# A change to a kernel

A Trainium2 kernel in raw Bass. Each change is traced through the code before it is run; then its result is given, and at the end why.

## The inputs

From the reference program:

~~~python
kernel_name = 'mk_seq_preln_d1_jaxref_r8_5135a7'
~~~

The reference program's inputs, by name, type and shape:

~~~text
L0_attn_x: float32 [32, 256, 128]
L0_attn_Wq: float32 [128, 1024]
L0_attn_bq: float32 [1024]
L0_attn_Wk: float32 [128, 1024]
L0_attn_bk: float32 [1024]
L0_attn_Wv: float32 [128, 1024]
L0_attn_bv: float32 [1024]
L0_attn_Wo: float32 [1024, 128]
L0_attn_bo: float32 [128]
L0_ffn_w_gate: float32 [352, 128]
L0_ffn_w_up: float32 [352, 128]
L0_ffn_w_down: float32 [128, 352]
~~~

## The kernel

This version passes the check below. Lines that stand in the diff are not repeated here, as marked.

~~~python
from contextlib import ExitStack
import numpy as np
import concourse.bass as bass
from concourse import mybir
P = 128
EPS = 1e-5
BLOCK = 16
MAXQ = 6.0
FLOOR = 1e-12
TIES_DOWN = 1.0 - 2.0**-22
C0 = float(341 * 2**14)
C2_ROOT = float(np.sqrt(2.0**22 / 6.0))
HEAD_DIM = 64
ALU = mybir.AluOpType
ACT = mybir.ActivationFunctionType
F32 = mybir.dt.float32
F32R = mybir.dt.float32r
BF16 = mybir.dt.bfloat16
AX_X = mybir.AxisListType.X
def preln_block(nc, x, Wq, bq, Wk, bk, Wv, bv, Wo, bo, w_gate, w_up, w_down, out):
    NB, L, D = x.shape
    HD = Wq.shape[1]
    F = w_gate.shape[0]
    T = L // P
    NP = HD // P
    H = HD // HEAD_DIM
    NC = H // 4
    assert D == P and T == 2 and F <= 3 * P and F % BLOCK == 0 and NB % 2 == 0
    XW = T * D
    HW = T * F
    TAIL = F - P
    GT = (F + P - 1) // P
# ... lines 33 to 39 stand in the diff
    out_v = out.rearrange("b (p t) d -> b p (t d)", t=T)
    with ExitStack() as ctx:
        def sb(name, shape, dt=F32):
            return ctx.enter_context(nc.sbuf_tensor(name, shape, dt))
        def ps(name):
            return ctx.enter_context(nc.psum_tensor(name, [P, 512], F32))
        def sem(name):
# ... lines 47 to 57 stand in the diff
        bo_row = sb("bo_row", [P, D])
        ffn_in = sb("ffn_in", [P, WN])
        ffn_y = sb("ffn_y", [P, WN])
        ffn_sq = sb("ffn_sq", [P, WN], BF16)
        ffn_u = sb("ffn_u", [P, WN])
        ffn_q = sb("ffn_q", [P, WN])
        ffn_tail = sb("ffn_tail", [P, P])
        ffn_sc = sb("ffn_sc", [P, 4, WN // BLOCK])
        w_hi = [sb(f"w{n}_hi", [P, F], F32R) for n in "gu"]
        w_lo = [sb(f"w{n}_lo", [P, F], F32R) for n in "gu"]
        wd_T = sb("wd_T", [P, 3, D])
        x_all = sb("x_all", [P, NB * XW])
        half = sb("half", [P, T])
        eps = sb("eps", [P, T])
        minus = sb("minus", [P, T])
        stat1 = sb("stat1", [P, T, 6])
        mv1 = sb("mv1", [P, T, 2])
        var1 = sb("var1", [P, T])
        rstd1 = sb("rstd1", [P, T])
        shift1 = sb("shift1", [P, 2, T])
        xa = [sb(f"xa{s}", [P, T, D]) for s in range(2)]
        xa_T = [sb(f"xa_T{s}", [P, XW]) for s in range(2)]
        G_hi = sb("G_hi", [P, D], F32R)
        G_lo = sb("G_lo", [P, D], F32R)
        GB = sb("GB", [P, NC, 512])
        M_sb = sb("M_sb", [P, D])
        stat2 = sb("stat2", [P, T, 6])
        mv2 = sb("mv2", [P, T, 2])
        var2 = sb("var2", [P, T])
        rstd2 = sb("rstd2", [P, T])
        shift2 = sb("shift2", [P, 2, T])
        xn = sb("xn", [P, XW])
        xsc = sb("xsc", [P, 4, XW // BLOCK])
        xy = sb("xy", [P, XW])
        xsq = sb("xsq", [P, XW], BF16)
        xu = sb("xu", [P, XW])
        xq = sb("xq", [P, XW])
        xz = sb("xz", [P, XW])
        xz_hi = sb("xz_hi", [P, XW], F32R)
        xz_lo = sb("xz_lo", [P, XW], F32R)
        silu = sb("silu", [P, T, F])
        h = sb("h", [P, HW])
        hsc = sb("hsc", [P, 4, HW // BLOCK])
        hy = sb("hy", [P, HW])
        hsq = sb("hsq", [P, HW], BF16)
        hu = sb("hu", [P, HW])
        hq = sb("hq", [P, HW])
        hz = sb("hz", [P, HW])
        hz_T = sb("hz_T", [P, T, 3 * P])
        ps_gb = [ps("ps_gb0"), ps("ps_gb1")]
        ps_x = ps("ps_x")
        ps_m = ps("ps_m")
        ps_gate = ps("ps_gate")
        ps_up = ps("ps_up")
# ... lines 112 to 121 stand in the diff
        s_wlo, s_ones, s_bo0, s_pad = sem("ffn_lo_ready"), sem("ones_set"), sem("bo_zeroed"), sem("ffn_rows_zeroed")
        s_st1, s_mv1, s_var1, s_rs1, s_sh1, s_xa = (sem("stat1_ready"), sem("mv1_ready"), sem("var1_ready"),
                                                    sem("rstd1_ready"), sem("shift1_ready"), sem("xa_ready"))
        s_gram, s_ghi, s_glo, s_xaT = sem("gram_psum"), sem("G_hi_ready"), sem("G_lo_ready"), sem("xa_T_ready")
        s_gbp, s_gbs, s_mp, s_ms = sem("GB_psum"), sem("GB_ready"), sem("M_psum"), sem("M_ready")
        s_o, s_x1 = sem("O_psum"), sem("x1_ready")
        s_st2, s_mv2, s_var2, s_rs2, s_sh2, s_xn = (sem("stat2_ready"), sem("mv2_ready"), sem("var2_ready"),
                                                    sem("rstd2_ready"), sem("shift2_ready"), sem("xn_ready"))
        s_xq, s_xy, s_xsq, s_xz = sem("x_quant_step"), sem("xy_ready"), sem("xsq_ready"), sem("xz_ready")
        s_zTp, s_zhi, s_zlo = sem("xz_T_psum"), sem("xz_hi_ready"), sem("xz_lo_ready")
        s_gu, s_silu, s_h = sem("gate_up_psum"), sem("silu_ready"), sem("h_ready")
        s_hq, s_hy, s_hsq, s_hz = sem("h_quant_step"), sem("hy_ready"), sem("hsq_ready"), sem("hz_ready")
        s_hTp, s_hT, s_dn = sem("hz_T_psum"), sem("hz_T_ready"), sem("down_psum")
        s_out, s_stored = sem("out_ready"), sem("out_stored")
        def after(eng, s, n, per=1, k=None):
            if isinstance(n, int) and n < 0:
                return
            eng.wait_ge(s, n * per + (per if k is None else k))
        def have(n):
            return not isinstance(n, int) or 0 <= n < NB
        def blocks(ap):
            return ap.rearrange("p (n b) -> p n b", b=BLOCK)
        def per_block(ap, width):
            return ap.unsqueeze(2).to_broadcast([P, width // BLOCK, BLOCK])
        def seq(b, at=0, width=XW):
            return x_all[:, bass.ds(b * XW + at, width)]
        def pipeline(eng, body):
            for i in range(DEPTH):
                body(i, i % 2)
            with eng.Fori(DEPTH, NB - 2, 2) as i:
                body(i, 0)
                body(i + 1, 1)
            for i in range(NB - 2, NB + DEPTH):
                body(i, i % 2)
        block = ctx.enter_context(nc.Block())
# ... lines 157 to 167 stand in the diff
            def step(i, s):
                b = i - DEPTH
                if have(b):
                    after(sp, s_out, b)
                    sp.dma_start(out_v[b], seq(b)).then_inc(s_stored, 16)
            pipeline(sp, step)
# ... lines 174 to 179 stand in the diff
            nc.gpsimd.memset(half[:, :], -0.5).then_inc(s_zero, 1)
            nc.gpsimd.memset(eps[:, :], EPS).then_inc(s_zero, 1)
            nc.gpsimd.memset(minus[:, :], -1.0).then_inc(s_zero, 1)
            for s in range(2):
                nc.gpsimd.memset(xa[s][:, :, D - 1:D], 1.0).then_inc(s_ones, 1)
            pool.wait_ge(s_eye0, 1)
            nc.gpsimd.affine_select(out=ident[:, :], in_=ident[:, :], compare_op=ALU.not_equal, fill=1.0, base=0,
                                    pattern=[[-1, P]], channel_multiplier=1).then_inc(s_eye, 1)
            pool.wait_ge(s_zero, 4)
            def rstd(b, mv, var, rs, shift, s_mv, s_var, s_rs, s_sh):
                after(pool, s_mv, b, T)
                nc.gpsimd.tensor_tensor(var[:, :], mv[:, :, 1], eps[:, :], ALU.add).then_inc(s_var, 1)
                nc.gpsimd.tensor_tensor(shift[:, 0, :], mv[:, :, 0], minus[:, :], ALU.mult).then_inc(s_var, 1)
                after(pool, s_var, b, 2)
                nc.gpsimd.tensor_tensor(rs[:, :], var[:, :], half[:, :], ALU.pow).then_inc(s_rs, 1)
                after(pool, s_rs, b)
                nc.gpsimd.tensor_tensor(shift[:, 1, :], shift[:, 0, :], rs[:, :], ALU.mult).then_inc(s_sh, 1)
            rstd(0, mv1, var1, rstd1, shift1, s_mv1, s_var1, s_rs1, s_sh1)
            def step(i, s):
                if have(i - 1):
                    rstd(i - 1, mv2, var2, rstd2, shift2, s_mv2, s_var2, s_rs2, s_sh2)
                if have(i + 1):
                    rstd(i + 1, mv1, var1, rstd1, shift1, s_mv1, s_var1, s_rs1, s_sh1)
# ... lines 203 to 244 stand in the diff
            def silu_of(b, t):
                after(act, s_gu, b, 2 * T, 2 * t + 1)
# ... lines 247 to 252 stand in the diff
                if have(V):
                    after(act, s_hy, V)
                    nc.scalar.activation(hsq[:, :], hy[:, :], ACT.Square, scale=C2_ROOT).then_inc(s_hsq, 1)
                if have(i):
                    after(act, s_glo, i)
                    nc.scalar.copy(xa_T[s][:, :], ps_x[:, X_T]).then_inc(s_xaT, 1)
                    gb_copy(i, 0)
                    gb_copy(i, 1)
                if have(U):
                    after(act, s_zTp, U)
                    nc.scalar.copy(xz_hi[:, :], ps_x[:, X_T]).then_inc(s_zhi, 1)
                if have(i):
                    gb_copy(i, 2)
                if have(X):
                    after(act, s_sh2, X)
                if have(U):
                    silu_of(U, 0)
                if have(X):
                    ln_apply(lambda t: seq(X, t * D, D), lambda t: xn[:, t * D:(t + 1) * D], rstd2, shift2, s_xn)
                if have(i):
                    gb_copy(i, 3)
                if have(i + 1):
                    after(act, s_sh1, i + 1)
                if have(U):
                    silu_of(U, 1)
                if have(i + 1):
                    ln1_apply(i + 1, 1 - s)
                if have(X):
                    after(act, s_xy, X)
                    nc.scalar.activation(xsq[:, :], xy[:, :], ACT.Square, scale=C2_ROOT).then_inc(s_xsq, 1)
                if have(V):
# ... lines 284 to 289 stand in the diff
            def ln_stats(b, stat, s_st):
                for t in range(T):
                    nc.vector.bn_stats(stat[:, t, :], seq(b, t * D, D)).then_inc(s_st, 1)
            def ln_aggr(stat, mv, s_mv):
                for t in range(T):
                    nc.vector.bn_aggr(mv[:, t, :], stat[:, t, :]).then_inc(s_mv, 1)
            def q_max(sc, src, s_q):
                nc.vector.tensor_reduce(sc[:, 0, :], blocks(src), AX_X, ALU.max,
                                        apply_absolute_value=True).then_inc(s_q, 1)
            def q_scale(sc, s_q, b):
                after(dve, s_q, b, 5, 1)
                nc.vector.tensor_scalar(sc[:, 1, :], sc[:, 0, :], 1.0 / MAXQ, FLOOR, ALU.mult, ALU.max).then_inc(s_q, 1)
            def q_recip(sc, s_q, b):
                after(dve, s_q, b, 5, 2)
                nc.vector.reciprocal(sc[:, 2, :], sc[:, 1, :]).then_inc(s_q, 1)
            def q_div(sc, src, y, width, s_q, s_y, b):
                after(dve, s_q, b, 5, 3)
                nc.vector.scalar_tensor_tensor(out=blocks(y), in0=blocks(src), scalar=TIES_DOWN,
                                               in1=per_block(sc[:, 2, :], width), op0=ALU.mult,
                                               op1=ALU.mult).then_inc(s_y, 1)
            def q_u(sq, y, u, s_q):
                nc.vector.scalar_tensor_tensor(out=u, in0=sq, scalar=C0, in1=y, op0=ALU.add,
                                               op1=ALU.subtract).then_inc(s_q, 1)
            def q_q(sq, u, q, s_q, b):
                after(dve, s_q, b, 5, 4)
                nc.vector.scalar_tensor_tensor(out=q, in0=sq, scalar=C0, in1=u, op0=ALU.add,
                                               op1=ALU.subtract).then_inc(s_q, 1)
            def q_z(sc, q, z, width, s_q, s_z, b):
                after(dve, s_q, b, 5, 5)
                nc.vector.tensor_tensor(blocks(z), blocks(q), per_block(sc[:, 1, :], width), ALU.mult).then_inc(s_z, 1)
            nc.vector.memset(ffn_in[LAST:P, (GT - 1) * P:GT * P], 0.0).then_inc(s_pad, 1)
            nc.vector.memset(ffn_in[LAST:P, (2 * GT - 1) * P:2 * GT * P], 0.0).then_inc(s_pad, 1)
            dve.wait_ge(s_x0, 16)
# ... lines 323 to 367 stand in the diff
                nc.vector.tensor_tensor(h[:, t * F:(t + 1) * F], ps_up[:, 0:F], silu[:, t, :],
# ... lines 369 to 374 stand in the diff
                                            ALU.subtract).then_inc(s_glo, 1)
                if have(X):
                    after(dve, s_o, X)
                    nc.vector.tensor_tensor(seq(X), ps_m[:, O_], seq(X), ALU.add).then_inc(s_x1, 1)
                if have(V):
                    after(dve, s_hsq, V)
                    q_u(hsq[:, :], hy[:, :], hu[:, :], s_hq)
                if have(X):
                    after(dve, s_x1, X)
                if have(W):
                    after(dve, s_dn, W)
                    nc.vector.tensor_tensor(seq(W), ps_h[0][:, 0:XW], seq(W), ALU.add).then_inc(s_out, 1)
                if have(X):
                    ln_stats(X, stat2, s_st2)
                    after(dve, s_st2, X, T)
                if have(V):
                    q_q(hsq[:, :], hu[:, :], hq[:, :], s_hq, V)
                if have(X):
                    ln_aggr(stat2, mv2, s_mv2)
                if have(U):
                    after(dve, s_zhi, U)
                    nc.vector.tensor_tensor(xz_lo[:, :], ps_x[:, X_T], xz_hi[:, :].bitcast(F32),
                                            ALU.subtract).then_inc(s_zlo, 1)
                if have(i + 1):
                    ln_stats(i + 1, stat1, s_st1)
                    after(dve, s_st1, i + 1, T)
                if have(V):
                    q_z(hsc, hq[:, :], hz[:, :], HW, s_hq, s_hz, V)
                if have(i + 1):
                    ln_aggr(stat1, mv1, s_mv1)
                if have(U):
                    h_product(U, 0)
                if have(X):
                    after(dve, s_xn, X, T)
                    q_max(xsc, xn[:, :], s_xq)
                    q_scale(xsc, s_xq, X)
                    q_recip(xsc, s_xq, X)
                if have(U):
                    h_product(U, 1)
                if have(X):
                    q_div(xsc, xn[:, :], xy[:, :], XW, s_xq, s_xy, X)
                if have(U):
                    after(dve, s_h, U, T)
                    q_max(hsc, h[:, :], s_hq)
                if have(X):
                    after(dve, s_xsq, X)
                    q_u(xsq[:, :], xy[:, :], xu[:, :], s_xq)
                if have(U):
                    q_scale(hsc, s_hq, U)
                if have(X):
                    q_q(xsq[:, :], xu[:, :], xq[:, :], s_xq, X)
                if have(U):
                    q_recip(hsc, s_hq, U)
                if have(X):
# ... lines 429 to 434 stand in the diff
            pipeline(dve, step)
# ... lines 436 to 446 stand in the diff
                                                   ident[:, :])
# ... lines 448 to 487 stand in the diff
                for t in range(T):
                    nc.tensor.transpose(ps_x[:, t * P:(t + 1) * P], xa[s][:, t, :], ident[:, :])
                for t in range(T):
                    last = nc.tensor.matmul(ps_x[:, GRAM], xa[s][:, t, :], xa[s][:, t, :], start=(t == 0),
                                            stop=(t == T - 1))
                last.then_inc(s_gram, 1)
            def attn_out(b, s):
                after(pe, s_ms, b)
                for t in range(T):
                    last = nc.tensor.matmul(ps_m[:, D + t * D:D + (t + 1) * D], xa_T[s][:, t * P:(t + 1) * P],
                                            M_sb[:, :], start=True, stop=True)
                last.then_inc(s_o, 1)
            def gb(i, c):
                if c == 0:
                    after(pe, s_ghi, i)
                if c < 2:
                    after(pe, s_gbs, i - 1, NC, c + 3)
                else:
                    after(pe, s_gbs, i, NC, c - 1)
                cols = slice(512 * c, 512 * c + 512)
                nc.tensor.matmul(ps_gb[c % 2][:, :], G_hi[:, :], B_hi[:, cols], start=True, stop=False)
                nc.tensor.matmul(ps_gb[c % 2][:, :], G_hi[:, :], B_lo[:, cols], start=False, stop=False)
                if c == 0:
                    after(pe, s_glo, i)
                nc.tensor.matmul(ps_gb[c % 2][:, :], G_lo[:, :], B_hi[:, cols], start=False,
                                 stop=True).then_inc(s_gbp, 1)
            def m_sum(i, c):
                if c == 0:
                    after(pe, s_x1, i - 1)
                after(pe, s_gbs, i, NC, c + 1)
                for k in range(4):
                    first, last = c == 0 and k == 0, c == NC - 1 and k == 3
                    mm = nc.tensor.matmul(ps_m[:, M_], A_T[:, 4 * c + k, :], GB[:, c, k * D:(k + 1) * D], start=first,
                                          stop=last)
                if last:
                    mm.then_inc(s_mp, 1)
            def z_transposes(b):
                after(pe, s_xz, b)
                for t in range(T):
                    last = nc.tensor.transpose(ps_x[:, t * P:(t + 1) * P], xz[:, t * P:(t + 1) * P], ident[:, :])
                last.then_inc(s_zTp, 1)
# ... lines 529 to 541 stand in the diff
                after(pe, s_hz, b)
                after(pe, s_out, b - 1)
                for t in range(T):
                    for k, at in enumerate((0, P, F - P)):
                        last = nc.tensor.transpose(ps_h[t][:, k * P:(k + 1) * P], hz[:, t * F + at:t * F + at + P],
                                                   ident[:, :])
                    last.then_inc(s_hTp, 1)
            def down(b):
                after(pe, s_hT, b, T)
                for t in range(T):
                    for k in range(3):
                        last = nc.tensor.matmul(ps_h[0][:, t * D:(t + 1) * D], hz_T[:, t, k * P:(k + 1) * P],
                                                wd_T[:, k, :], start=(k == 0), stop=(k == 2))
# ... lines 555 to 560 stand in the diff
                    attn_out(X, 1 - s)
                if have(i):
                    gb(i, 0)
                    gb(i, 1)
                    after(pe, s_xaT, i)
                if have(U):
                    z_transposes(U)
                if have(i):
                    m_sum(i, 0)
                    gb(i, 2)
                if have(U):
                    gate_up(U, 0)
                if have(i):
                    m_sum(i, 1)
                    gb(i, 3)
                if have(U):
                    gate_up(U, 1)
                if have(i):
                    m_sum(i, 2)
                if have(V):
                    h_transposes(V)
                if have(i):
                    m_sum(i, 3)
                if have(V):
                    down(V)
            pipeline(pe, step)
_INS = ["L0_attn_x", "L0_attn_Wq", "L0_attn_bq", "L0_attn_Wk", "L0_attn_bk", "L0_attn_Wv", "L0_attn_bv", "L0_attn_Wo",
        "L0_attn_bo", "L0_ffn_w_gate", "L0_ffn_w_up", "L0_ffn_w_down"]
def kernel(**inputs):
    import concourse.bacc as bacc
    from concourse.bass_utils import run_bass_kernel_spmd
    nc = bacc.Bacc("TRN2", target_bir_lowering=False, num_devices=1)
    arrays, args = {}, []
    for name in _INS:
        a = np.ascontiguousarray(inputs[name])
        arrays[f"in_{name}_dram"] = a
        args.append(nc.dram_tensor(f"in_{name}_dram", a.shape, mybir.dt.from_np(a.dtype), kind="ExternalInput").ap())
    shape = inputs["L0_attn_x"].shape
    args.append(nc.dram_tensor("out_0_dram", shape, F32, kind="ExternalOutput").ap())
    preln_block(nc, *args)
    r = run_bass_kernel_spmd(nc, [arrays], core_ids=[0])
    return r.results[0]["out_0_dram"]
~~~

## The check

Each version is built for the chip and then run in the instruction-level simulator with its race detector on. The run must end, and the outputs must be finite and agree with the reference within bounds. A version can fail by a data race, a semaphore race, a deadlock, NaN or inf, wrong values, a read of memory that it has not written, or a refusal by the build. The simulator fills memory that was never written with NaN and refuses most reads of bytes that still belong to an earlier tile. The race detector takes semaphore waits and drains, with what follows from them, as order. Queue order serves between TensorE's matmuls and transposes, except in the row-tile case below; on another engine it does not order a compute instruction's write after an earlier compute instruction's read, whatever the distance. It also counts as data races, when nothing orders them, two engines on one PSUM bank and 32-partition quadrant, reads included; two matmuls from different row tiles of one tiling mode into one bank and quadrant; and two Pool instructions in which different Q7 cores both read or both write the same 16 partitions, the cores being counted from each operand's start partition. A wait on an engine's compute instruction covers its earlier compute instructions. Most reads of SBUF or PSUM bytes last written under another tensor's name are refused, padding included.

## Change 1, to the kernel above

~~~diff
--- before.py
+++ after.py
@@ -33,7 +33,6 @@
     LAST = F - (GT - 1) * P
     DOWN = 2 * GT * P
     WN = DOWN + F
-    HEADS = [8 * g + 2 * k + r for g in range(H // 8) for r in range(2) for k in range(4)]
     SCALE = float(HEAD_DIM) ** -0.5
     DEPTH = 4
     x_v = x.rearrange("b (p t) d -> p b (t d)", t=T)
@@ -47,11 +46,12 @@
             return ctx.enter_context(nc.semaphore(name))
         ident = sb("ident", [P, P])
         wqkv_in = [sb(f"w{n}_in", [P, HD]) for n in "qkv"]
-        wo_in = sb("wo_in", [P, NP, D])
         bias_in = sb("bias_in", [3 * NP, P])
         bias_T = sb("bias_T", [P, 3 * NP])
-        wT = [sb(f"w{n}_T", [P, NP, P]) for n in "qkv"]
-        wTc = [sb(f"w{n}_Tc", [P, NP, P]) for n in "qkv"]
+        w_last = sb("w_last", [P, 3, NP])
+        wkv_T = [sb(f"w{n}_T", [P, NP, P]) for n in "kv"]
+        wq_T = sb("wq_T", [P, H, P])
+        wo_in = sb("wo_in", [P, H, D])
         A_T = sb("A_T", [P, H, P])
         B_hi = sb("B_hi", [P, H * D], F32R)
         B_lo = sb("B_lo", [P, H * D], F32R)
@@ -112,10 +112,12 @@
         ps_h = [ps("ps_h0"), ps("ps_h1")]
         X_T, GRAM = slice(0, XW), slice(XW, XW + D)
         M_, O_ = slice(0, D), slice(D, D + XW)
-        s_wattn, s_wffn, s_misc = sem("w_attn_in"), sem("w_ffn_in"), sem("bias_in_s")
+        s_win = [sem(f"w{n}_loaded") for n in "qkvo"]
+        s_wffn, s_misc = sem("w_ffn_in"), sem("bias_in_s")
         s_x0, s_xrest, s_bo = sem("x_first_in"), sem("x_rest_in"), sem("bo_in")
         s_zero, s_eye0, s_eye = sem("zeroed"), sem("eye_zeroed"), sem("eye_ready")
-        s_wtp, s_wts, s_wtc, s_bT = sem("wT_psum"), sem("wT_copied"), sem("wT_centred"), sem("bias_T_s")
+        s_wtp, s_wlast, s_wtc, s_bT = sem("wT_psum"), sem("w_last_copied"), sem("wT_centred"), sem("bias_T_s")
+        s_wpad, s_qbias = sem("head_blocks_zeroed"), sem("wT_bias_copied")
         s_abp, s_as, s_bhi, s_blo = sem("AB_psum"), sem("A_copied"), sem("B_hi_copied"), sem("B_lo_copied")
         s_fq, s_fsq, s_fz, s_ftp, s_fts = (sem("ffn_quant_step"), sem("ffn_sq_ready"), sem("ffn_z_ready"),
                                            sem("ffn_T_psum"), sem("ffn_T_copied"))
@@ -157,11 +159,21 @@
         @block.sync
         def _(sp):
             sp.dma_start(x_all[:, 0:2 * XW].rearrange("p (b w) -> p b w", w=XW), x_v[:, 0:2, :]).then_inc(s_x0, 16)
-            for w, W in zip(wqkv_in, (Wq, Wk, Wv)):
-                sp.dma_start(w[:, :], W).then_inc(s_wattn, 16)
-            sp.dma_start(wo_in[:, :, :], Wo.rearrange("(c p) n -> p c n", p=P)).then_inc(s_wattn, 16)
             for n, b in enumerate((bq, bk, bv)):
                 sp.dma_start(bias_in[n * NP:(n + 1) * NP, :], b.rearrange("(c p) -> c p", p=P)).then_inc(s_misc, 16)
+            for n, (w, W) in enumerate(zip(wqkv_in, (Wq, Wk, Wv))):
+                sp.dma_start(w[:, :], W).then_inc(s_win[n], 16)
+            sp.wait_ge(s_wpad, 2)
+            for r in range(2):
+                rows = slice(r * HEAD_DIM, (r + 1) * HEAD_DIM)
+                sp.dma_start(wo_in[rows, r:H:2, :],
+                             Wo.rearrange("(c p) n -> p c n", p=P)[rows, :, :]).then_inc(s_win[3], 16)
+            for n, W in enumerate((w_gate, w_up)):
+                full = (GT - 1) * P
+                sp.dma_start(ffn_in[:, n * GT * P:n * GT * P + full].rearrange("p (c k) -> p c k", k=P),
+                             W[0:full, :].rearrange("(c p) k -> p c k", p=P)).then_inc(s_wffn, 16)
+                sp.dma_start(ffn_in[0:LAST, n * GT * P + full:(n + 1) * GT * P], W[full:F, :]).then_inc(s_wffn, 16)
+            sp.dma_start(ffn_in[:, DOWN:WN], w_down).then_inc(s_wffn, 16)
             sp.dma_start(x_all[:, 2 * XW:].rearrange("p (b w) -> p b w", w=XW), x_v[:, 2:NB, :]).then_inc(s_xrest, 16)
             sp.wait_ge(s_bo0, 1)
             sp.dma_start(bo_row[P - 1:P, :], bo.rearrange("(a d) -> a d", a=1)).then_inc(s_bo, 16)
@@ -174,6 +186,9 @@
             sp.wait_ge(s_stored, 16 * NB)
         @block.gpsimd
         def _(pool):
+            for r in range(2):
+                nc.gpsimd.memset(wo_in[(1 - r) * HEAD_DIM:(2 - r) * HEAD_DIM, r:H:2, :], 0.0).then_inc(s_wpad, 1)
+                pool.wait_ge(s_wpad, r + 1)
             nc.gpsimd.memset(ident[:, :], 0.0).then_inc(s_eye0, 1)
             nc.gpsimd.memset(bo_row[:, :], 0.0).then_inc(s_bo0, 1)
             nc.gpsimd.memset(ffn_tail[:, 0:P - LAST], 0.0).then_inc(s_zero, 1)
@@ -203,42 +218,35 @@
             pipeline(pool, step)
         @block.scalar
         def _(act):
-            for n, W in enumerate((w_gate, w_up)):
-                full = (GT - 1) * P
-                act.dma_start(ffn_in[:, n * GT * P:n * GT * P + full].rearrange("p (c k) -> p c k", k=P),
-                              W[0:full, :].rearrange("(c p) k -> p c k", p=P)).then_inc(s_wffn, 16)
-                act.dma_start(ffn_in[0:LAST, n * GT * P + full:(n + 1) * GT * P], W[full:F, :]).then_inc(s_wffn, 16)
-            act.dma_start(ffn_in[:, DOWN:WN], w_down).then_inc(s_wffn, 16)
-            for n in range(3):
-                for c in range(2):
-                    act.wait_ge(s_wtp, 2 * n + c + 1)
-                    nc.scalar.copy(wT[n][:, 4 * c:4 * c + 4, :].rearrange("p a b -> p (a b)"),
-                                   ps_gb[c][:, :]).then_inc(s_wts, 1)
-            act.wait_ge(s_wtp, 7)
-            nc.scalar.copy(bias_T[:, :], ps_x[:, 0:3 * NP]).then_inc(s_bT, 1)
-            act.wait_ge(s_fq, 4)
-            nc.scalar.activation(ffn_sq[:, :], ffn_y[:, :], ACT.Square, scale=C2_ROOT).then_inc(s_fsq, 1)
-            for g in range(NC):
-                act.wait_ge(s_abp, g + 1)
-                nc.scalar.activation(A_T[:, 4 * g:4 * g + 4, :].rearrange("p a b -> p (a b)"),
-                                     [ps_gate, ps_up][g % 2][:, :], ACT.Copy, scale=SCALE).then_inc(s_as, 1)
-            for g in range(NC):
-                act.wait_ge(s_abp, NC + g + 1)
-                nc.scalar.copy(B_hi[:, 512 * g:512 * g + 512], ps_h[g % 2][:, :]).then_inc(s_bhi, 1)
-            for n, bank in enumerate((ps_gate, ps_up)):
-                act.wait_ge(s_ftp, n + 1)
-                nc.scalar.copy(w_hi[n][:, :], bank[:, 0:F]).then_inc(s_fts, 1)
-            act.wait_ge(s_ftp, 3)
-            nc.scalar.copy(wd_T[:, :, :].rearrange("p a b -> p (a b)"), ps_m[:, 0:3 * P]).then_inc(s_fts, 1)
+            def ln_apply_first():
+                act.wait_ge(s_ones, 2)
+                after(act, s_sh1, 0)
+                ln1_apply(0, 0)
+            def weights():
+                act.wait_ge(s_wtp, 7)
+                nc.scalar.copy(bias_T[:, :], ps_x[:, 0:3 * NP]).then_inc(s_bT, 1)
+                for g in range(NC):
+                    act.wait_ge(s_abp, g + 1)
+                    nc.scalar.activation(A_T[:, 4 * g:4 * g + 4, :].rearrange("p a b -> p (a b)"),
+                                         [ps_gate, ps_up][g % 2][:, :], ACT.Copy, scale=SCALE).then_inc(s_as, 1)
+                for g in range(NC):
+                    act.wait_ge(s_abp, NC + g + 1)
+                    nc.scalar.copy(B_hi[:, 512 * g:512 * g + 512], ps_h[g % 2][:, :]).then_inc(s_bhi, 1)
+            def ffn_square():
+                act.wait_ge(s_fq, 4)
+                nc.scalar.activation(ffn_sq[:, :], ffn_y[:, :], ACT.Square, scale=C2_ROOT).then_inc(s_fsq, 1)
+            def ffn_copies():
+                for n, bank in enumerate((ps_gate, ps_up)):
+                    act.wait_ge(s_ftp, n + 1)
+                    nc.scalar.copy(w_hi[n][:, :], bank[:, 0:F]).then_inc(s_fts, 1)
+                act.wait_ge(s_ftp, 3)
+                nc.scalar.copy(wd_T[:, :, :].rearrange("p a b -> p (a b)"), ps_h[0][:, 0:3 * P]).then_inc(s_fts, 1)
             def ln_apply(src, dst, rs, shift, s_done):
                 for t in range(T):
                     nc.scalar.activation(dst(t), src(t), ACT.Identity, bias=shift[:, 1, t:t + 1],
                                          scale=rs[:, t:t + 1]).then_inc(s_done, 1)
             def ln1_apply(b, s):
                 ln_apply(lambda t: seq(b, t * D, D - 1), lambda t: xa[s][:, t, 0:D - 1], rstd1, shift1, s_xa)
-            act.wait_ge(s_ones, 2)
-            after(act, s_sh1, 0)
-            ln1_apply(0, 0)
             def gb_copy(i, c):
                 after(act, s_gbp, i, NC, c + 1)
                 nc.scalar.copy(GB[:, c, :], ps_gb[c % 2][:, :]).then_inc(s_gbs, 1)
@@ -247,6 +255,8 @@
                 nc.scalar.activation(silu[:, t, :], ps_gate[:, 0:F], ACT.Silu).then_inc(s_silu, 1)
             def step(i, s):
                 X, U, V = i - 1, i - 2, i - 3
+                if isinstance(i, int) and i == 2:
+                    ffn_copies()
                 if have(i):
                     after(act, s_gram, i)
                     nc.scalar.copy(G_hi[:, :], ps_x[:, GRAM]).then_inc(s_ghi, 1)
@@ -284,6 +294,10 @@
                     for t in range(T):
                         after(act, s_hTp, V, T, t + 1)
                         nc.scalar.copy(hz_T[:, t, :], ps_h[t][:, 0:3 * P]).then_inc(s_hT, 1)
+                if isinstance(i, int) and i == 0:
+                    ffn_square()
+            ln_apply_first()
+            weights()
             pipeline(act, step)
         @block.vector
         def _(dve):
@@ -323,45 +337,63 @@
             ln_stats(0, stat1, s_st1)
             after(dve, s_st1, 0, T)
             ln_aggr(stat1, mv1, s_mv1)
-            dve.wait_ge(s_zero, 4)
-            dve.wait_ge(s_wffn, 80)
-            dve.wait_ge(s_pad, 2)
-            q_max(ffn_sc, ffn_in[:, :], s_fq)
-            q_scale(ffn_sc, s_fq, 0)
-            q_recip(ffn_sc, s_fq, 0)
-            dve.wait_ge(s_fq, 3)
-            nc.vector.scalar_tensor_tensor(out=blocks(ffn_y[:, :]), in0=blocks(ffn_in[:, :]), scalar=TIES_DOWN,
-                                           in1=per_block(ffn_sc[:, 2, :], WN), op0=ALU.mult,
-                                           op1=ALU.mult).then_inc(s_fq, 1)
-            dve.wait_ge(s_fsq, 1)
-            nc.vector.scalar_tensor_tensor(out=ffn_u[:, :], in0=ffn_sq[:, :], scalar=C0, in1=ffn_y[:, :], op0=ALU.add,
-                                           op1=ALU.subtract).then_inc(s_fq, 1)
-            dve.wait_ge(s_fq, 5)
-            nc.vector.scalar_tensor_tensor(out=ffn_q[:, :], in0=ffn_sq[:, :], scalar=C0, in1=ffn_u[:, :], op0=ALU.add,
-                                           op1=ALU.subtract).then_inc(s_fq, 1)
-            dve.wait_ge(s_fq, 6)
-            nc.vector.tensor_tensor(blocks(ffn_y[:, :]), blocks(ffn_q[:, :]), per_block(ffn_sc[:, 1, :], WN),
-                                    ALU.mult).then_inc(s_fz, 1)
-            dve.wait_ge(s_fz, 1)
-            nc.vector.tensor_copy(ffn_tail[:, P - LAST:P], ffn_y[:, DOWN + (GT - 1) * P:WN]).then_inc(s_fz, 1)
+            nc.vector.memset(wq_T[0:HEAD_DIM, 1:H:2, :], 0.0).then_inc(s_pad, 1)
+            nc.vector.memset(wq_T[HEAD_DIM:P, 0:H:2, :], 0.0).then_inc(s_pad, 1)
+            HN = NP // 2
+            for n in range(3):
+                for c in range(2):
+                    pairs = slice(c * HN, (c + 1) * HN)
+                    bank = ps_gb[c][:, :].rearrange("p (a b) -> p a b", b=P)
+                    dve.wait_ge(s_wtp, 2 * n + c + 1)
+                    nc.vector.tensor_copy(w_last[:, n, pairs], bank[:, :, P - 1]).then_inc(s_wlast, 1)
+                    dve.wait_ge(s_wlast, 2 * n + c + 1)
+                    for r in range(2):
+                        rows = slice(r * HEAD_DIM, (r + 1) * HEAD_DIM) if n == 0 else slice(0, P)
+                        dst = wq_T[rows, 2 * c * HN + r:2 * (c + 1) * HN:2, :] if n == 0 else wkv_T[n - 1][:, pairs, :]
+                        if n == 0 or r == 1:
+                            nc.vector.tensor_tensor(dst[:, :, 0:P - 1], bank[rows, :, 0:P - 1],
+                                                    w_last[rows, n, pairs].unsqueeze(2).to_broadcast(
+                                                        [rows.stop - rows.start, HN, P - 1]),
+                                                    ALU.subtract).then_inc(s_wtc, 1)
             dve.wait_ge(s_bT, 1)
-            for n in range(3):
-                dve.wait_ge(s_wts, 2 * n + 2)
-                nc.vector.tensor_tensor(wTc[n][:, :, 0:P - 1], wT[n][:, :, 0:P - 1],
-                                        wT[n][:, :, P - 1:P].to_broadcast([P, NP, P - 1]),
-                                        ALU.subtract).then_inc(s_wtc, 1)
-                nc.vector.tensor_copy(wTc[n][:, :, P - 1:P],
-                                      bias_T[:, n * NP:(n + 1) * NP].unsqueeze(2)).then_inc(s_wtc, 1)
+            for r in range(2):
+                rows = slice(r * HEAD_DIM, (r + 1) * HEAD_DIM)
+                nc.vector.tensor_copy(wq_T[rows, r:H:2, P - 1], bias_T[rows, 0:NP]).then_inc(s_qbias, 1)
+            for n in (1, 2):
+                nc.vector.tensor_copy(wkv_T[n - 1][:, :, P - 1], bias_T[:, n * NP:(n + 1) * NP]).then_inc(s_qbias, 1)
             for g in range(NC):
                 dve.wait_ge(s_bhi, g + 1)
                 nc.vector.tensor_tensor(B_lo[:, 512 * g:512 * g + 512], ps_h[g % 2][:, :],
                                         B_hi[:, 512 * g:512 * g + 512].bitcast(F32), ALU.subtract).then_inc(s_blo, 1)
-            for n, bank in enumerate((ps_gate, ps_up)):
-                dve.wait_ge(s_fts, n + 1)
-                nc.vector.tensor_tensor(w_lo[n][:, :], bank[:, 0:F], w_hi[n][:, :].bitcast(F32),
-                                        ALU.subtract).then_inc(s_wlo, 1)
             dve.wait_ge(s_bo, 16)
-            dve.wait_ge(s_xrest, 16)
+            def ffn_quantise_1():
+                dve.wait_ge(s_zero, 4)
+                dve.wait_ge(s_wffn, 80)
+                dve.wait_ge(s_pad, 4)
+                q_max(ffn_sc, ffn_in[:, :], s_fq)
+                q_scale(ffn_sc, s_fq, 0)
+                q_recip(ffn_sc, s_fq, 0)
+                dve.wait_ge(s_fq, 3)
+                nc.vector.scalar_tensor_tensor(out=blocks(ffn_y[:, :]), in0=blocks(ffn_in[:, :]), scalar=TIES_DOWN,
+                                               in1=per_block(ffn_sc[:, 2, :], WN), op0=ALU.mult,
+                                               op1=ALU.mult).then_inc(s_fq, 1)
+            def ffn_quantise_2():
+                dve.wait_ge(s_fsq, 1)
+                nc.vector.scalar_tensor_tensor(out=ffn_u[:, :], in0=ffn_sq[:, :], scalar=C0, in1=ffn_y[:, :],
+                                               op0=ALU.add, op1=ALU.subtract).then_inc(s_fq, 1)
+                dve.wait_ge(s_fq, 5)
+                nc.vector.scalar_tensor_tensor(out=ffn_q[:, :], in0=ffn_sq[:, :], scalar=C0, in1=ffn_u[:, :],
+                                               op0=ALU.add, op1=ALU.subtract).then_inc(s_fq, 1)
+                dve.wait_ge(s_fq, 6)
+                nc.vector.tensor_tensor(blocks(ffn_y[:, :]), blocks(ffn_q[:, :]), per_block(ffn_sc[:, 1, :], WN),
+                                        ALU.mult).then_inc(s_fz, 1)
+                dve.wait_ge(s_fz, 1)
+                nc.vector.tensor_copy(ffn_tail[:, P - LAST:P], ffn_y[:, DOWN + (GT - 1) * P:WN]).then_inc(s_fz, 1)
+            def ffn_low_parts():
+                for n, bank in enumerate((ps_gate, ps_up)):
+                    dve.wait_ge(s_fts, n + 1)
+                    nc.vector.tensor_tensor(w_lo[n][:, :], bank[:, 0:F], w_hi[n][:, :].bitcast(F32),
+                                            ALU.subtract).then_inc(s_wlo, 1)
             def h_product(b, t):
                 after(dve, s_silu, b, T, t + 1)
                 after(dve, s_gu, b, 2 * T, 2 * t + 2)
@@ -369,6 +401,10 @@
                                         ALU.mult).then_inc(s_h, 1)
             def step(i, s):
                 X, U, V, W = i - 1, i - 2, i - 3, i - 4
+                if isinstance(i, int) and i == 1:
+                    dve.wait_ge(s_xrest, 16)
+                if isinstance(i, int) and i == 2:
+                    ffn_low_parts()
                 if have(i):
                     after(dve, s_ghi, i)
                     nc.vector.tensor_tensor(G_lo[:, :], ps_x[:, GRAM], G_hi[:, :].bitcast(F32),
@@ -429,6 +465,8 @@
                     q_z(xsc, xq[:, :], xz[:, :], XW, s_xq, s_xz, X)
                 if have(U):
                     q_div(hsc, h[:, :], hy[:, :], HW, s_hq, s_hy, U)
+                if isinstance(i, int) and i < 2:
+                    (ffn_quantise_1, ffn_quantise_2)[i]()
                 if have(i):
                     after(dve, s_mp, i)
                     nc.vector.tensor_tensor(M_sb[:, :], ps_m[:, M_], bo_row[:, :], ALU.add).then_inc(s_ms, 1)
@@ -436,11 +474,11 @@
         @block.tensor
         def _(pe):
             pe.wait_ge(s_eye, 1)
-            pe.wait_ge(s_wattn, 64)
             for n in range(3):
+                pe.wait_ge(s_win[n], 16)
                 for c in range(2):
                     if n:
-                        pe.wait_ge(s_wts, 2 * (n - 1) + c + 1)
+                        pe.wait_ge(s_wtc, 2 * c + 2 if n == 1 else 4 + c + 1)
                     for k in range(4):
                         j = 4 * c + k
                         last = nc.tensor.transpose(ps_gb[c][:, k * P:(k + 1) * P], wqkv_in[n][:, j * P:(j + 1) * P],
@@ -448,40 +486,45 @@
                     last.then_inc(s_wtp, 1)
             pe.wait_ge(s_misc, 48)
             nc.tensor.transpose(ps_x[:, 0:3 * NP], bias_in[:, :], ident[0:3 * NP, 0:3 * NP]).then_inc(s_wtp, 1)
-            pe.wait_ge(s_wtc, 6)
+            pe.wait_ge(s_wtc, 8)
+            pe.wait_ge(s_qbias, 4)
+            pe.wait_ge(s_pad, 4)
             for g in range(NC):
                 if g >= 2:
                     pe.wait_ge(s_as, g - 1)
-                for k in range(4):
-                    hd = HEADS[4 * g + k]
-                    r = slice(HEAD_DIM * (hd % 2), HEAD_DIM * (hd % 2) + HEAD_DIM)
-                    last = nc.tensor.matmul([ps_gate, ps_up][g % 2][:, k * P:(k + 1) * P], wTc[1][r, hd // 2, :],
-                                            wTc[0][r, hd // 2, :], start=True, stop=True)
+                for k in range(2):
+                    j = 2 * g + k
+                    last = nc.tensor.matmul([ps_gate, ps_up][g % 2][:, 2 * k * P:2 * (k + 1) * P], wkv_T[0][:, j, :],
+                                            wq_T[:, 2 * j:2 * j + 2, :].rearrange("p a b -> p (a b)"), start=True,
+                                            stop=True)
                 last.then_inc(s_abp, 1)
+            pe.wait_ge(s_win[3], 32)
             for g in range(NC):
                 if g >= 2:
                     pe.wait_ge(s_blo, g - 1)
-                for k in range(4):
-                    hd = HEADS[4 * g + k]
-                    r = slice(HEAD_DIM * (hd % 2), HEAD_DIM * (hd % 2) + HEAD_DIM)
-                    last = nc.tensor.matmul(ps_h[g % 2][:, k * P:(k + 1) * P], wTc[2][r, hd // 2, :],
-                                            wo_in[r, hd // 2, :], start=True, stop=True)
+                for k in range(2):
+                    j = 2 * g + k
+                    last = nc.tensor.matmul(ps_h[g % 2][:, 2 * k * P:2 * (k + 1) * P], wkv_T[1][:, j, :],
+                                            wo_in[:, 2 * j:2 * j + 2, :].rearrange("p a b -> p (a b)"), start=True,
+                                            stop=True)
                 last.then_inc(s_abp, 1)
-            pe.wait_ge(s_fz, 2)
-            pe.wait_ge(s_as, NC)
-            for n, bank in enumerate((ps_gate, ps_up)):
-                for k in range(GT):
-                    at = (n * GT + k) * P
-                    last = nc.tensor.transpose(bank[:, k * P:(k + 1) * P], ffn_y[:, at:at + P], ident[:, :])
+            def ffn_transposes():
+                pe.wait_ge(s_fz, 2)
+                pe.wait_ge(s_as, NC)
+                pe.wait_ge(s_blo, NC)
+                for n, bank in enumerate((ps_gate, ps_up)):
+                    for k in range(GT):
+                        at = (n * GT + k) * P
+                        last = nc.tensor.transpose(bank[:, k * P:(k + 1) * P], ffn_y[:, at:at + P], ident[:, :])
+                    last.then_inc(s_ftp, 1)
+                for k in range(3):
+                    src = ffn_y[:, DOWN + k * P:DOWN + (k + 1) * P] if k < 2 else ffn_tail[:, :]
+                    last = nc.tensor.transpose(ps_h[0][:, k * P:(k + 1) * P], src, ident[:, :])
                 last.then_inc(s_ftp, 1)
-            for k in range(3):
-                src = ffn_y[:, DOWN + k * P:DOWN + (k + 1) * P] if k < 2 else ffn_tail[:, :]
-                last = nc.tensor.transpose(ps_m[:, k * P:(k + 1) * P], src, ident[:, :])
-            last.then_inc(s_ftp, 1)
-            pe.wait_ge(s_fts, 3)
+                pe.wait_ge(s_fts, 3)
+                pe.wait_ge(s_wlo, 2)
             pe.wait_ge(s_blo, NC)
             pe.wait_ge(s_bT, 1)
-            pe.wait_ge(s_wlo, 2)
             def gram(i, s):
                 after(pe, s_xa, i, T)
                 after(pe, s_zlo, i - 3)
@@ -529,13 +572,14 @@
             def gate_up(b, t):
                 after(pe, s_h, b if t else b - 1, T, 1 if t else T)
                 z = slice(t * P, (t + 1) * P)
+                if t == 0:
+                    after(pe, s_zhi, b)
                 for n, bank in enumerate((ps_gate, ps_up)):
-                    if n == 0 and t == 0:
-                        after(pe, s_zhi, b)
                     nc.tensor.matmul(bank[:, 0:F], xz_hi[:, z], w_hi[n][:, :], start=True, stop=False)
                     nc.tensor.matmul(bank[:, 0:F], xz_hi[:, z], w_lo[n][:, :], start=False, stop=False)
-                    if n == 0 and t == 0:
-                        after(pe, s_zlo, b)
+                if t == 0:
+                    after(pe, s_zlo, b)
+                for n, bank in enumerate((ps_gate, ps_up)):
                     nc.tensor.matmul(bank[:, 0:F], xz_lo[:, z], w_hi[n][:, :], start=False,
                                      stop=True).then_inc(s_gu, 1)
             def h_transposes(b):
@@ -555,6 +599,8 @@
                 last.then_inc(s_dn, 1)
             def step(i, s):
                 X, U, V = i - 1, i - 2, i - 3
+                if isinstance(i, int) and i == 2:
+                    ffn_transposes()
                 if have(i):
                     gram(i, s)
                 if have(X):
~~~

### Trace

1. The diff, in order.
 - HEADS goes.
 - `wo_in` becomes [P, H, D]. `wT`/`wTc` are replaced by `w_last`, `wkv_T` and `wq_T`.
 - Semaphores: `s_wattn` and `s_wts` go; `s_win[4]`, `s_wlast`, `s_wpad` and `s_qbias` arrive.
 - SP: DMA order changes, `wo_in` loads in two halves, and the FFN loads move here from ACT.
 - Pool: two `wo_in` memsets.
 - ACT: LN1 of sequence 0 comes first, then `weights()`. FFN square moves to the end of step 0 and FFN copies to the start of step 2.
 - DVE: centring is read straight from `ps_gb`, and the FFN quantisation is split over steps 0 and 1. `ffn_low_parts` runs in step 2 and the `s_xrest` wait in step 1.
 - PE: new waits, paired K=128 matmuls with N=256, FFN transposes in step 2 with w_down going to `ps_h[0]`, and `gate_up` reordered.

2. Sizes. NP=8, H=16, NC=4, HN=4. Old space per partition: six 4 KiB tensors plus a 4 KiB `wo_in`, 28 KiB. New: 8 + 8 + 8 KiB plus 96 bytes. It shrinks. Five more semaphores net is small against the 256 on the core, of which some are reserved.

3. `wo_in`. Pool zeroes rows 64:128 of even heads (r=0) and rows 0:64 of odd heads (r=1). The DMAs fill `wo_in[rows, r:H:2, :]`: rows 0:64 even, rows 64:128 odd, each [64, 8, 128], matching `(c p) n -> p c n` restricted to the rows, because head 2c+r sits in half r of chunk c. All bytes are covered once. Does the Pool core counting bite, since a memset from partition 64 uses cores counted from there? `pool.wait_ge(s_wpad, r + 1)` follows each memset, so the next Pool instruction is ordered. SP waits for 2 before the DMAs and PE waits `s_win[3]` at 32, which is two full increments, so the zeros are ordered before PE through SP.

4. Transposes and centring. n=0: each c gives two `s_wtc` increments (c=0: 1, 2; c=1: 3, 4). n=1: 5, 6. n=2: 7, 8. PE reuses `ps_gb[c]` for n=1 after `2 * c + 2`, namely 2 and 4, and for n=2 after 5 and 6. Those are exactly the last reads of each bank, and a wait on the DVE subtraction also covers the earlier `w_last` copy. DVE reads bank 0 only while PE writes bank 1.
 `w_last` read after write: `dve.wait_ge(s_wlast, 2 * n + c + 1)` stands between. The subtraction has one PSUM and one SBUF input, which is legal, and shapes are [64, 4, 127] or [128, 4, 127].

5. Is `wq_T` complete? The memsets cover rows 0:64 odd and rows 64:128 even. Data goes to slices 0:8:2, 1:8:2, 8:16:2 and 9:16:2 (c=0, c=1), columns 0:126. Column 127 comes from `bias_T[rows, 0:NP]`, [64, 8]. `wkv_T` gets columns 0:126 and the bias column. PE waits `s_wtc` 8, `s_qbias` 4 and `s_pad` 4; DVE makes exactly four of each of the last two. Nothing is left as NaN, which matters because zeros multiply `wkv_T`.

6. Values. For pair j the product `wkv_T[0][:, j, :]`.T @ `wq_T[:, 2j:2j+2, :]` sums 128 rows, 64 of them zero, so each 128-column half equals the former per-head product. The same holds for `wo_in`. Group g now holds heads 4g to 4g+3 in both A_T and B, so `m_sum` still pairs equal heads; only the order of addition moves. Two starts in one bank clear bits only, and no chain stays open there.

7. Preamble liveness. ACT first waits `s_ones` and `s_sh1`: Pool needs `s_mv1`, which DVE gives after `s_x0` alone. PE reaches `s_wtp` 7 needing only DVE centring. ACT then gives `s_bT`, DVE the bias copies, PE the A groups (`s_as` 1, 2) and the B groups (`s_blo` 1, 2). No cycle.

8. What did the removed pre-loop waits protect? `ps_gb` in `gb(0, c)`: PE has waited `s_wtc` 8. `ps_x`: `s_bT`. `ps_m`: now first used by `m_sum`. A_T: no direct wait for `s_as` 4 before the loop. But `pe.wait_ge(s_blo, NC)` follows `s_bhi` 4, an ACT instruction behind all A_T copies, and such a wait covers them.

9. Step 0. DVE works through `ln_stats(1)`, whose x came in the first DMA, then `ffn_quantise_1`: `s_wffn` 80 is five DMAs, `s_pad` 4, and `s_fq` goes 1, 2, 3, 4. ACT finishes `gb_copy` 0 to 3 and LN1 of 1 before waiting `s_fq` 4, so PE can still finish `m_sum(0, 3)`. DVE does not wait for the square in this step.

10. Step 1. `s_xrest` is waited before `ln_stats(2)`. ACT's read of seq(2) follows DVE through Pool's `s_sh1`. `ffn_quantise_2` waits `s_fsq` 1, already given by ACT at the end of step 0, and takes `s_fq` to 5 and 6. The rewrite of `ffn_y` is behind `s_fsq` and `s_fq` 5, so both readers are done. `s_fz` ends at 2.

11. Step 2. PE waits `s_fz` 2 from step 1, `s_as` 4 and `s_blo` 4, so `ps_gate`, `ps_up` and `ps_h[0]` are free. ACT copies gate, up, then `ps_h[0]`; DVE reads gate after `s_fts` 1 and up after 2, when ACT is on another bank. PE blocks on `s_fts` 3 and `s_wlo` 2 before `gram(2)`, and both engines run these blocks first in their step 2, so no engine needs `gram(2)` earlier. `gate_up(0)` and the first `down` (step 3) come later. The tail of `pipeline` starts at NB-2, above 2 whenever the loop runs.

12. `gate_up`. The two accumulations sit in separate banks. Increments remain gate then up, 2t+1 and 2t+2, so `silu_of` and `h_product` still match. `s_zhi` precedes the hi products and `s_zlo` the lo ones. At t=1, both waits have already been passed.

13. Weighing. The riskiest new access is PE writing `ps_h[0]`, `ps_gate` and `ps_up` in step 2; `pe.wait_ge(s_as, NC)` and `pe.wait_ge(s_blo, NC)` close it, with `s_fts` and `s_wlo` closing the reuse. A remaining doubt is rounding from the changed head order ahead of a block quantiser, which should be tiny. The forecast is that the check is passed.

Verdict before the run: it passes the check (chance of passing: 88 in 100).

### Result

The version passed the check.

## Why change 1 passed

A near version failed with a data race:

~~~text
RaceCondition: Serialization hazard (Pool instruction with Q7 core 0 writing SBUF partitions 64-79 then Pool instruction with Q7 core 4 writing SBUF partitions 64-79): the earlier instruction is Pool instruction #5 and engine Pool is only synchronized with Pool instructions through #4 when the current instruction issues; two Q7 cores both reading, or both writing, the same 16 SBUF partitions at the same time can corrupt data and hang the Pool engine (seen on trn2 hardware). Make the Pool engine wait for the earlier instruction's completion before it issues the current one.
Earlier instruction:
[cut]
~~~

From that version to this one:

~~~diff
--- before.py
+++ after.py
@@ -189,4 +189,5 @@
             for r in range(2):
                 nc.gpsimd.memset(wo_in[(1 - r) * HEAD_DIM:(2 - r) * HEAD_DIM, r:H:2, :], 0.0).then_inc(s_wpad, 1)
+                pool.wait_ge(s_wpad, r + 1)
             nc.gpsimd.memset(ident[:, :], 0.0).then_inc(s_eye0, 1)
             nc.gpsimd.memset(bo_row[:, :], 0.0).then_inc(s_bo0, 1)
~~~

The weak place is the Pool preamble. For `r = 0` the new memset zeroes `wo_in[64:128, 0:H:2, :]`. The message counts Q7 cores from the operand's start partition, so core 0 writes partitions 64-79. `nc.gpsimd.memset(ident[:, :], 0.0)` starts at partition 0 and spans 128, so there core 4 writes 64-79. Two cores writing the same 16 partitions with no wait between is the hazard.

The near version differs only in lacking `pool.wait_ge(s_wpad, r + 1)`, and its run reports exactly core 0 then core 4 on 64-79. The cut message does not name the pair; the likely one is the `r = 0` memset and the `ident` memset. The `r = 1` memset starts at partition 0 and uses cores 0 to 3 on 0-63, the same mapping as `ident`, so it is not the core 0 party.

In this version the wait for 1 follows the first memset and the wait for 2 follows the second, both before `ident` is written. The rule comes from the message and the check. The Trainium skill's GPSIMD page supports it: consecutive Pool instructions are no barrier between cores. `sp.wait_ge(s_wpad, 2)` holds back only SP's later DMAs, the `wo_in` loads first among them, not the next Pool instruction.

On a chip. No chip run of this version is shown, and a pass in the simulator leaves that open.

The trace in hindsight. The forecast was right. Step 3 decided it: it asked about cores counted from partition 64 and closed with the right line, though it did not name `ident` as the likely partner.

Step 4, "DVE reads bank 0 only while PE writes bank 1", is false: PE may be waiting, or writing `ps_x` after the last `ps_gb` transposes.

Step 5, "columns 0:126", is false as a slice: the code writes `0:P - 1`, that is 0:127.

Step 7, "needing only DVE centring", is false: PE also waits `s_eye` 1, `s_win[n]` 16 and `s_misc` 48. None of these depends on ACT, so its lack of a cycle stands.

The pass settles step 13's rounding doubt for the tested inputs.

To carry over. When a Pool memset that starts above partition 0 is added, map its Q7 cores from that start, compare them with the Pool instructions before and after it on the same 16 partitions, and look for a Pool wait for the earlier instruction's completion, or a Pool drain, between; a wait on another engine alone does not serve.
